# A change to a kernel

A Trainium2 kernel in raw Bass. Each change is traced through the code before it is run; then its result is given, and at the end why.

## The inputs

From the reference program:

~~~python
kernel_name = 'mk_gnn_preln_d2_gnn_r8_53c5c5'
~~~

The reference program's inputs, by name, type and shape:

~~~text
x: float32 [12500, 64]
src: int32 [412500]
dst: int32 [412500]
edge_type_65: int32 [412500]
L1_gnn_W: float32 [2, 65, 64, 64]
L1_gnn_root: float32 [2, 64, 64]
L1_gnn_bias: float32 [2, 64]
L1_gnn_res_W: float32 [2, 64, 64]
L1_gnn_res_b: float32 [2, 64]
~~~

## The kernel

This version passes the check below. Parts that the changes do not touch are left out, as marked.

~~~python
import concourse.bass as bass
from concourse import mybir
from collections import namedtuple
from contextlib import ExitStack
P = 128
W = P // 2
Turn = namedtuple("Turn", "s m n u v y s_half n_half h_half loads gathers then")
class Chain:
    def __init__(self, eng, sem):
        self.eng, self.sem, self.n, self.base = eng, sem, 0, 0
    def __call__(self, ins, wait_alone=None):
        self.n += 1
# ... lines 13 to 18 left out
        self.before, self.per = self.n, per
        self.base, self.n = i * per + self.before, 0
    def leave(self, rounds):
        assert self.n == self.per, (self.n, self.per)
# ... lines 23 to 27 left out
def gnn_kernel(nc, N, E, R, D, x, src, dst, etype, rel_W, root, bias, res_W, res_b,
# ... lines 29 to 32 left out
    S = NB
# ... lines 34 to 36 left out
    NBK = TAILS[-1] + 1
# ... lines 38 to 40 left out
    K = T // J
# ... lines 42 to 45 left out
    CH = -(-(ET + 2 * T) // P)
    ETP = CH * P
    RUN = P + 1
    RX = R + 2
    YW = RX * D
    BANK = 512
    YC = -(-YW // BANK)
# ... lines 53 to 56 left out
    KS = K - 3
    BODY = (1, 0, 1, 1, 1, 1, 0, 1, 1, 1)
    BG, BH = sum(BODY), len(BODY)
    BODIES = (NBK - 5) // (BG + BH)
    LEAVE = NBK - 3 - BODIES * (BG + BH)
    LAST = LEAVE // 2 - (1 - LEAVE // 2 % 2)
    Q = 1 + BODIES * BG + LAST
    NH = NBK - 1 - Q
    ALONE = NH - 1 - BODIES * BH - LAST
    ND = P // 2
    CC = 8
# ... lines 68 to 76 stand in the diff
    assert T == J * K and S % 2 == 0 and NBK * P * RX < 1 << 24
    assert FC * NBK <= BANK and N + OFF < FAR_SRC and Q % 2 == 0 and ALONE in range(4)
    HP_WORDS = NBK * 3 * D // 2
    XTRA = max(2 * GB * P, HP_WORDS + Q * T - 3 * ETP)
    HP0 = 3 * ETP + XTRA - HP_WORDS
    CELLS = (FULL + (1 if REST else 0) + 1) * P
    ctx = ExitStack()
    with ctx:
        def sb(name, shape, dt):
            return ctx.enter_context(nc.sbuf_tensor(name, shape, dt))
# ... lines 87 to 92 left out
                   for l in range(2)]
        key_row = nc.dram_tensor("key_row", [1 + ETP, P], f32, kind="Internal").ap()
        dump = nc.dram_tensor("dump", [P, 2, 16], f32, kind="Internal").ap()
        y_rows = [t.rearrange("(n r) d -> n (r d)", r=RX) for t in y_table]
        x_sb = sb("x_sb", [P, NBK, D], f32)
        edges = sb("edges", [P, 3 * ETP + XTRA], i32)
        src_i = edges[:, 0:ETP]
        extra = edges[:, ETP:ETP + XTRA]
# ... lines 101 to 107 stand in the diff
        onehot = sb("onehot", [P, J, K, W], f32)
        w_raw = sb("w_raw", [P, YW], f32)
        ystage = sb("ystage", [P, 2, SG * BANK], f32)
        w_parts = sb("w_parts", [P, 3, YW], bf16)
        agg_t = sb("agg_t", [P, 2, 2 * P], f32)
        brow = sb("brow", [1, 3 * D], f32)
        ones = sb("ones", [1, P], f32)
        idx_st = sb("idx_st", [P, 2 * J, K], i32)
# ... lines 116 to 141 left out
        nrm = sb("nrm", [P, 4, NE], f32)
# ... lines 143 to 145 left out
        over = sb("over", [P, NH], bf16)
        def flat(t):
            return t[:, :, :].rearrange("p a b -> p (a b)") if len(t.shape) == 3 \
                else t[:, :, :, :].rearrange("p a b c -> p (a b c)")
        w_scr = flat(w_parts).bitcast(f32)
        parts_of = [w_parts[:, :, :],
                    scr[:, 0:3 * YW // 2].bitcast(bf16).rearrange("p (a n) -> p a n", a=3)]
        raw = {"src": w_scr[:, 0:ETP].bitcast(i32), "type": w_sb[:, :].bitcast(i32),
               "dst": scr[:, 0:ETP].bitcast(i32),
               "next": pair_i[:, :], "run": key_col[:, :].bitcast(i32)}
        f_src, f_pair = w_scr[:, 0:ETP], w_sb[:, :]
        f_rel, f_key = scr[:, ETP:2 * ETP], w_raw[:, 0:ETP]
        in_win = flat(rows)[:, 0:ETP // 2].bitcast(bf16)
        ordered = flat(onehot)[:, 0:ETP // 2].bitcast(bf16)
        run_short = flat(ystage)[:, 0:ETP // 2].bitcast(bf16)
        src_lo = key_col[:, 0:ET].bitcast(bf16).rearrange("p (t b) -> p t b", b=2)
        src_hi = pair_i[:, 0:ET].bitcast(bf16).rearrange("p (t b) -> p t b", b=2)
        src_bits = w_raw[:, 0:ETP].bitcast(i32)
        lo_half = w_scr[:, ETP:ETP + ET // K * SIGNS]
        signs_sb = flat(rows)[:, ETP // 2:ETP // 2 + NBK]
        diff = flat(rows)[:, ETP // 2 + P:ETP // 2 + 2 * P]
        hist_oh = flat(ystage).bitcast(bf16)[:, 0:4 * K * P].rearrange("p (a k n) -> p a k n", a=2, k=K)
# ... lines 168 to 173 left out
        same = w_raw[:, KR * P:].bitcast(bf16)[:, 0:KS * 3 * P].rearrange("p (k n) -> p k n", k=KS)
        if ETP >= 2 * KR * P:
# ... lines 176 to 178 left out
        key_b.append(w_raw[:, 0:KR * P])
        HT0 = max(ETP + ET // K * SIGNS, 2 * QB * D)
# ... lines 181 to 183 left out
        def t_buf(n):
            t_at[0] += n
            assert t_at[0] <= 3 * YW // 2
# ... lines 187 to 191 left out
        head_cnt, head_sum = t_buf(NBK), t_buf(P)
        tau = t_buf(NBK).bitcast(i32)
        below_f, start_i = t_buf(GB), t_buf(GB * GROUPS).bitcast(i32)
        node_i, tau_base = upper[:, 0:NBK].bitcast(i32), t_buf(NBK)
        rows_at = extra[:, 0:2 * GB * P].rearrange("p (v k e) -> p v k e", v=2, k=GB)
        head_oh_lo = flat(ystage)[:, 0:CH * P // 2].bitcast(bf16).rearrange("p (c n) -> p c n", c=CH)
        head_oh_hi = flat(ystage)[:, CH * P // 2:CH * (P + NE) // 2].bitcast(bf16)\
            .rearrange("p (c n) -> p c n", c=CH)
# ... lines 200 to 211 stand in the diff
        slot_i, slot_lo, slot_hi = (small[:, k * D:(k + 1) * D].bitcast(i32) for k in (6, 7, 8))
        node_lo = flat(rr)[:, 0:2 * D].bitcast(bf16).rearrange("p (v c b) -> p v c b", v=2, b=2)
        node_hi = flat(rr)[:, 2 * D:4 * D].bitcast(bf16).rearrange("p (v c b) -> p v c b", v=2, b=2)
        RC, OC = J * K * (D + 1), J * K * W
        odd_home = (w_raw[:, :], w_scr, w_scr)
        assert RC + OC <= YW
        def rows_of(l, u):
            if u == 0 or ROOM[l] == J:
# ... lines 220 to 228 left out
        def g_buf(n):
            g_at[0] += n
            return flat(onehot)[:, g_at[0] - n:g_at[0]]
# ... lines 232 to 240 left out
        cells_of = {name: nc.dram_tensor(f"{name}_cells", [CELLS], i32, kind="Internal").ap()
                    for name in ("src", "dst")}
        slot_table = nc.dram_tensor("slot_table", [GROUPS * GB * P, 2 * D], i32, kind="Internal").ap()
        col_table = nc.dram_tensor("col_table", [2, P, ETP], i32, kind="Internal").ap()
# ... lines 245 to 250 left out
        deg_ps = pb("deg_ps")
        hist_ps = [(y_ps[0], y_ps[1]), (signs_ps, deg_ps)]
# ... lines 253 to 277 left out
        g_idx_ready = sem("g_idx_ready")
        g_turned = sem("g_turned")
        g_eq_ready = sem("g_eq_ready")
        g_gathered = [sem(f"g_gathered{k}") for k in range(4)]
        g_rows_ready = sem("g_rows_ready")
        g_summed = sem("g_summed")
        g_new_ready = sem("g_new_ready")
        block_loaded = [sem(f"block_loaded{l}") for l in range(3)]
# ... lines 286 to 292 stand in the diff
        tr_done = sem("tr_done")
        tr_read = sem("tr_read")
        src_read = sem("src_read")
        f_ready = {k: sem(f"{k}_f") for k in ("src", "rel", "key", "pair")}
        key_saved = sem("key_saved")
        hist_ready = sem("hist_ready")
        hist_done = sem("hist_done")
        signs_ready = sem("signs_ready")
# ... lines 301 to 314 left out
        w_ready = [sem(f"w_ready{l}") for l in range(2)]
# ... lines 316 to 337 left out
        HEAD = P - OFF % P
# ... lines 339 to 342 left out
        assert XF + 2 + (XR > 0) == NBK and YG == 3
        def y_cols(c):
            return min(BANK, YW - c * BANK)
        def group_cols(g):
            return min(SG * BANK, YW - g * SG * BANK)
        Y_AFTER = ((), (0, 1), range(2, YG))
        def turns_from(i, s, m, kinds, then):
            out = []
            for k, gathers in enumerate(kinds):
                n = s + m
                out.append(Turn(s=i * BG + s, m=i * BH + m, n=i * (BG + BH) + n, u=s % 2, v=m % 2, y=n % 2,
                                s_half=i * (BG // 2) + s // 2, n_half=i * ((BG + BH) // 2) + n // 2,
                                h_half=i * ((BG + BH) // 2) + (n - 1) // 2, loads=i * (BH // 2) + (m + 1) // 2 + 1,
                                gathers=gathers, then=kinds[k + 1] if k + 1 < len(kinds) else then))
                s, m = s + gathers, m + 1
            return out
        def body_turns(i):
            return turns_from(i, 1, 1, BODY, BODY[0])
        FIRST = turns_from(0, 0, 0, (1,), BODY[0] if BODIES else 1)[0]
        LEAVING = turns_from(0, 1 + BODIES * BG, 1 + BODIES * BH, (1,) + (0,) * ALONE + (1,) * (LAST - 1), 0)
        def spread_root_at(n):
            return 2 * n + 2
# ... lines 365 to 368 left out
        def _(sp):
            def load_weights(l):
                wv = w_raw[:, :].rearrange("d (r k) -> d r k", k=D)
                for half in (0, D):
                    sp.dma_start(wv[half:half + D, 0:R, :], rel_W[l].rearrange("r d k -> d r k"))\
                      .then_inc(w_loaded[l], 16)
                    sp.dma_start(wv[half:half + D, R, :], root[l]).then_inc(w_loaded[l], 16)
                    sp.dma_start(wv[half:half + D, R + 1, :], res_W[l]).then_inc(w_loaded[l], 16)
# ... lines 377 to 393 left out
            for to, of in ((iota_f, iota_row), (pcol, part_col), (tbase, tile_base), (ident, ident_in),
                           (diff, step_diff)):
                sp.dma_start(to if to is diff else to[:, :], of).then_inc(loaded["consts"], 16)
# ... lines 397 to 405 left out
            for name, of in (("src", src), ("dst", dst)):
                to = cells_of[name]
                sp.dma_start(to[0:FULL * P].rearrange("(p c) -> p c", p=P),
                             of[0:FULL * P].rearrange("(p c) -> p c", p=P)).then_inc(cells_saved, 16)
                if REST:
                    sp.dma_start(to[FULL * P:E].rearrange("(p c) -> p c", p=1),
                                 of[FULL * P:E].rearrange("(p c) -> p c", p=1)).then_inc(cells_saved, 16)
                sp.wait_ge(far_filled, 1)
                sp.dma_start(to[E:CELLS].rearrange("(p c) -> p c", p=1), rows_at[0:1, 0, :, :]
# ... lines 415 to 417 left out
            sp.dma_start(key_row[1:1 + ETP, :].rearrange("(c p) e -> p c e", p=P),
                         f_key.rearrange("p (c e) -> p c e", e=P)).then_inc(key_saved, 16)
            sp.dma_start(key_row[0:1, :], f_key[P - 1:P, ETP - P:ETP]).then_inc(key_saved, 16)
            def save_slots(g):
                n = min(GB, NH - g * GB)
                sp.wait_ge(slots_landed[g % 2], 32 * (sum(min(GB, NH - k * GB) for k in range(g % 2, g + 1, 2))))
# ... lines 424 to 431 left out
            def load_keys(m, j):
                of = key_row[m * K:m * K + KR, :] if isinstance(m, int) else key_row[bass.ds(m * K, KR), :]
# ... lines 434 to 438 left out
            def load_rr(l, s, par):
                sp.dma_start(rr[:, par, :], y_rows[l - 1][bass.ds(s * P, P), R * D:YW])\
                  .then_inc(rr_loaded[l][par], 16)
            def save_y(l, s, u, parts=range(YG), at=None):
                at = s if at is None else at
                for g in parts:
                    slot = (YG * u + g) % 2
                    wait_alone(sp, y_read[l], s * YC + min(g * SG + SG, YC) + 1)
                    sp.dma_start(y_rows[l][bass.ds(at * P, P), g * SG * BANK:g * SG * BANK + group_cols(g)],
# ... lines 448 to 454 left out
            with sp.If(in_windows == 1):
                sp.wait_ge(tr_done, 3 * TG)
                sp.wait_ge(key_saved, 32)
                load_weights(0)
                sp.wait_ge(tr_read, 4 * TG)
                for a, of in enumerate((key_col.bitcast(i32), pair_i)):
                    sp.dma_start(col_table[a], of).then_inc(cols_saved, 16)
                for slot in range(2):
                    sp.dma_start(dump[:, slot, :], ystage[:, slot, 0:16]).then_inc(y_saved[0][slot], 16)
                for v in range(2):
# ... lines 465 to 472 stand in the diff
                        load_slots(now.m + 2, now.v)
                    if now is not FIRST:
                        save_y(0, now.n - 1, 1 - now.y, at=now.m + Q)
                    if now.gathers:
                        save_y(0, now.n, now.y, at=now.s)
                sp_turn(FIRST)
                if BODIES:
                    with sp.Fori(0, BODIES) as i:
# ... lines 481 to 486 stand in the diff
                    sp.dma_start(to, col_table[a]).then_inc(cols_back, 16)
                for j in range(J - 1):
                    load_keys(j, j)
                save_y(0, NH + Q - 1, (NH + Q - 1) % 2, at=NH + Q)
                save_y(0, NH + Q, (NH + Q) % 2, at=Q)
                for l in (1, 2):
                    if l < 2:
                        for slot in range(2):
                            sp.dma_start(dump[:, slot, :], ystage[:, slot, 0:16]).then_inc(y_saved[l][slot], 16)
                    if l >= 1:
# ... lines 497 to 499 left out
                        sp.dma_start(rr[:, 0, :], y_rows[l - 1][0:P, R * D:YW]).then_inc(rr_loaded[l][0], 16)
                    if l == 1:
                        sp.wait_ge(w_ready[1], 1)
# ... lines 503 to 526 left out
            with sp.Else():
                sp.wait_ge(key_saved, 32)
                load_weights(0)
# ... lines 530 to 537 left out
                for kind in range(4):
                    def load_edges(t, rows_n):
                        for a, of in enumerate((src, dst, etype)):
                            col_of = of[bass.ds(t * P, rows_n)] if not isinstance(t, int) else \
# ... lines 542 to 557 left out
                    if l >= 1:
                        sp.dma_start(rr[:, 0, :], y_rows[l - 1][0:P, R * D:YW]).then_inc(rr_loaded[l][0], 16)
                    sp.wait_ge(tile_through, kind * (TILES + 1) + TILES + 1)
                    def load_block(s):
                        wait_alone(sp, block_read[l], s + 1)
                        sp.dma_start(g_block, sums_table[kind][bass.ds(s * P, P), :] if not isinstance(s, int)
# ... lines 564 to 580 left out
                    if l < 2:
                        all_y_saved(l)
                        if l == 0:
                            load_weights(1)
                            load_biases(1)
            for b0, b1, finished in ((2, S - 2, S - 1), (S - 2, XF + 2, NBK + 1)):
                sp.wait_ge(h_ready[2], finished)
                at = HEAD + (b0 - 2) * P
                sp.dma_start(out[at:at + (b1 - b0) * P, :].rearrange("(b p) d -> p b d", p=P), x_sb[:, b0:b1, :])\
# ... lines 590 to 595 left out
        def _(pool):
            c0 = FULL // P * P
            for name, value in (("src", NBK * P - OFF), ("dst", -1), ("type", -1), ("next", 1 << 20),
                                ("run", 1 << 20)):
                pool.memset(raw[name][:, (c0 - P if name == "run" else c0):ETP], value).then_inc(fill, 1)
# ... lines 601 to 607 left out
            pool.memset(flat(ystage), 0.0).then_inc(fill, 1)
            pool.memset(ones_col[:, :], 1.0).then_inc(fill, 1)
            pool.memset(flat(agg_t), 0.0).then_inc(fill, 1)
# ... lines 611 to 618 left out
            def nodes_of(g):
                return node_f[:, Q + 1 + g * GB:min(Q + 1 + g * GB + GB, NBK)]
            def members(g):
                return min(GB, NH - g * GB)
            def landed_of(g):
                return sum(members(k) for k in range(g % 2, g + 1, 2))
            def gather_heads(g):
                for k in range(members(g)):
                    b = Q + 1 + g * GB + k
# ... lines 628 to 631 left out
            def find_starts(g):
                n = members(g)
                pool.wait_ge(row_landed[g % 2], 16 * landed_of(g))
                at = rows_at[:, g % 2, 0:n, :]
                at_f = at.bitcast(f32)
                todo(pool.tensor_copy(at_f, at))
# ... lines 638 to 643 left out
                first = tau_base[:, Q + 1 + g * GB:Q + 1 + g * GB + n]
                todo(pool.tensor_tensor(first, first, at_f[:, :, 0:1].rearrange("p k e -> p (k e)"), ALU.add))
                todo(pool.tensor_copy(start_i[:, g * GB:g * GB + n], first))
# ... lines 647 to 675 left out
            pool.memset(flat(rows), 1.0).then_inc(rows_centred, 1)
# ... lines 677 to 679 left out
            with pool.If(in_windows == 1):
                for l in range(3):
# ... lines 682 to 697 left out
                    with pool.Fori(0, S // 2 - 1 if l else Q // 2) as i:
# ... lines 699 to 706 left out
            with pool.Else():
                for kind in range(4):
                    sums, top = (pair_table, NB * P * R - 1) if kind == 0 else (sums_table[kind], NBK * P - 1)
                    def gather(to, table, idx, top=None):
                        more = {} if top is None else {"bounds_check": top, "oob_is_err": False}
                        pool.indirect_dma_start(out=to, out_offset=None, in_=table,
                                                in_offset=bass.IndirectOffsetOnAxis(ap=idx, axis=0), **more)\
                            .then_inc(g_gathered[kind], 16)
                    def add_tile(t):
# ... lines 716 to 721 left out
                        wait_alone(pool, g_new_ready, kind * TILES + t + 1)
# ... lines 723 to 742 left out
        def _(act):
# ... lines 744 to 746 left out
            def turn(a, to):
                for g in range(TG):
# ... lines 749 to 751 left out
                    nc.scalar.activation(to[:, c0:c1], y_ps[n % 2][:, 0:c1 - c0], ACT.Copy)\
# ... lines 753 to 757 left out
            nc.scalar.activation(head_cnt, sums_ps[0][:, 0:NBK], ACT.Copy).then_inc(heads_copied, 1)
            act.wait_ge(heads_summed, 2)
            nc.scalar.activation(head_sum[0:NBK, :], sums_ps[1][0:NBK, 0:P], ACT.Copy).then_inc(heads_copied, 1)
            act.wait_ge(heads_summed, 3)
            nc.scalar.activation(tau, sums_ps[0][:, 0:NBK], ACT.Copy).then_inc(tau_ready, 1)
            nc.scalar.activation(tau_base, sums_ps[0][:, 0:NBK], ACT.Copy, scale=float(P)).then_inc(tau_ready, 1)
# ... lines 764 to 779 left out
            root_of(1, nrm[:, 0, 0:NBK], nrm[:, 0, 0:NBK], bias=eps[:, :])
            root_of(2, nrm[:, 1, 0:NBK], nrm[:, 1, 0:NBK])
            def stage(l, s, u, j):
                q0 = s * T + j * K
                idx = pair_i if l else src_i
                of = idx[:, q0:q0 + K] if isinstance(s, int) else idx[:, bass.ds(q0, K)]
                nc.scalar.activation(idx_of(l, u, j), of, ACT.Copy).then_inc(idx_staged[l], 1)
            def read_sums(l, s, par):
                act.wait_ge(agg_done[l], s * J + ROOM[l])
                act.wait_ge(block_done[l], s + 1)
                nc.scalar.activation(agg_t[0:D + 1, par, :], sums_ps[par][0:D + 1, 0:2 * P], ACT.Copy)\
                  .then_inc(sums_read[l], 1)
            def copy_hT(l, s, v=0):
                act.wait_ge(hT_done[l], s + 1 + 1)
                nc.scalar.activation(hT[:, v, :, :].rearrange("p a n -> p (a n)"), t_ps[:, 0:2 * P], ACT.Copy)\
                  .then_inc(hT_ready[l], 1)
            def emit_y(l, s, u, i, parts=range(YG), copied=False):
                for g in parts:
# ... lines 798 to 801 left out
                    for c in range(g * SG, min(g * SG + SG, YC)):
                        act.wait_ge(y_done[l], s * YC + c + 1)
                        o = (c - g * SG) * BANK
                        nc.scalar.activation(ystage[:, n % 2, o:o + y_cols(c)],
                                             y_ps[c % 2][:, 0:y_cols(c)], ACT.Copy).then_inc(y_read[l], 1)
            act.wait_ge(flag_ready, 1)
            in_windows = act.value_load(flag[0:1, 0:1], min_val=0, max_val=1)
            with act.If(in_windows == 1):
# ... lines 810 to 818 stand in the diff
                    root_of(n, col[:, 2:3], mv[:, 1:2], bias=eps[:, :])
                act.wait_ge(agg_done[0], J)
                for j in range(J):
                    stage(0, 0, 0, j)
                nc.scalar.activation(tick[:, 0:1], eps[:, :], ACT.Copy).then_inc(sums_read[0], 1)
                nc.scalar.activation(col[:, 3:4], eps[:, :], ACT.Copy).then_inc(y_read[0], 1)
                turn(2, key_col)
                turn(3, pair_i)
                def cast_rows():
                    for a in range(3):
                        for n, (b0, b1) in enumerate(block_parts):
                            if a:
                                act.wait_ge(rest_ready, PARTS + (a - 1) * PARTS + n + 1)
                            elif HP0 + b1 * 3 * D // 2 > ETP + XTRA:
                                act.wait_ge(cols_saved, 32)
                            nc.scalar.activation(h_cols[:, b0:b1, a * D:(a + 1) * D], xc[:, b0:b1, :], ACT.Copy)\
                              .then_inc(part_ready, 1)
                def act_turn(now):
                    root = spread_root_at(now.n)
                    if now.gathers:
                        read_sums(0, now.s, 1 - now.u)
                        if not isinstance(now.s, int) or now.s + 1 < Q:
                            for j in range(J):
                                stage(0, now.s + 1, 1 - now.u, j)
                    if now is FIRST:
# ... lines 844 to 856 stand in the diff
                    deg_root(root + (3 if now.gathers else 1))
                    if now is not FIRST:
                        emit_y(0, now.n - 1, 1 - now.y, now.h_half, copied=True)
                    if now.gathers:
                        emit_y(0, now.n, now.y, now.n_half, copied=True)
                act_turn(FIRST)
                if BODIES:
                    with act.Fori(0, BODIES) as i:
# ... lines 865 to 868 left out
                n, root = Q + NH, spread_root_at(Q + NH)
                read_sums(0, Q, 1)
                spread_root(root)
                deg_root(root + 1)
                copy_hT(0, n - 1, (n - 1) % 2)
                spread_root(root + 2)
# ... lines 875 to 877 left out
                for l in (1, 2):
# ... lines 879 to 883 left out
                    nc.scalar.activation(tick[:, l:l + 1], eps[:, :], ACT.Copy).then_inc(sums_read[l], 1)
                    if l < 2:
                        nc.scalar.activation(col[:, 3:4], eps[:, :], ACT.Copy).then_inc(y_read[l], 1)
                    def act_step(i, u, last=False):
                        s = i * 2 + u
                        more = not isinstance(s, int) or s + ahead < S
# ... lines 890 to 911 left out
            with act.Else():
                for l in range(2):
                    nc.scalar.activation(col[:, 3:4], eps[:, :], ACT.Copy).then_inc(y_read[l], 1)
# ... lines 915 to 925 left out
        def _(pe):
# ... lines 927 to 977 left out
            nc.tensor.matmul(block_ps[0:1, 0:NH], ones_col[:, :], over[:, :], start=True, stop=True)\
# ... lines 979 to 1007 left out
            def turn_block(l, s, par, first=True):
                width = D + 1 if l == 0 else D
                pe.wait_ge(sums_read[l], s + 2 if first else s + 1)
                pe.wait_ge(block_read[l], s + 1)
                halves = ([(1 - par, 0)] if first else []) + [(par, P)]
# ... lines 1013 to 1018 left out
            with pe.If(in_windows == 1):
# ... lines 1020 to 1025 left out
                def add_tiles(s, u, j, half, k0, k1):
                    if k0 == 0:
# ... lines 1028 to 1031 left out
                        pe.wait_ge(gathered[0][u][j], half * (16 * K) + 16 * K)
# ... lines 1033 to 1035 left out
                                               onehot_of(0, u)[:, j, k, :], start=False, stop=False)
                    if k1 == K:
                        if j == J - 1:
                            ins = clear_sums(u, D + 1, start=False, stop=True)
                        ins.then_inc(agg_done[0], 1)
                def turn_slots(m):
                    wait_alone(pe, slots_used, m + 1)
                    for half in (0, D):
# ... lines 1044 to 1063 stand in the diff
                    for b in range(b0, b1):
                        ins = nc.tensor.matmul(block_ps[:, 0:3 * D],
                                               counts.rearrange("p (n h) -> p h n", h=NBK)[:, b, :], h_cols[:, b, :],
                                               start=b == 0, stop=b == NBK - 1)
                    if b1 == NBK:
# ... lines 1069 to 1081 stand in the diff
                                    pe.wait_ge(applied_read, m + 1)
                            apply_part(m, NBK * at // parts, NBK * (at + 1) // parts)
                            at += 1
                            if tiles_of and at == parts // 2:
                                add_tiles(*tiles_of)
                THIRDS = [(0, 4), (4, 8), (8, K)] if K > 8 else [(0, 1), (1, 2), (2, K)]
                def pe_turn(now):
                    s, m, n, gathers = now.s, now.m, now.n, now.gathers
                    more, first = not isinstance(m, int) or m + 1 < NH, now is FIRST
                    if first:
                        for j in range(J - 1):
                            add_tiles(s, now.u, j, now.s_half, 0, K)
                        pe.wait_ge(part_ready, 4 * PARTS)
                    else:
                        pe.wait_ge(y_read[0], n * YC - YC + 1)
                    count_chunk(m, 0)
                    pe.wait_ge(applied_read, m + 1)
                    if gathers:
# ... lines 1100 to 1106 stand in the diff
                            if not first:
                                pe.wait_ge(hT_ready[0], n)
                            turn_h(0, n)
                        if gathers and k <= 6 and not first:
                            add_tiles(s, now.u, (k - 1) // 3, now.s_half, *THIRDS[(k - 1) % 3])
                    if gathers:
                        pe.wait_ge(block_read[0], s + 2)
                    if more:
                        turn_slots(m + 1)
                    ys = ([] if first else [(n - 1, 1 - now.y)]) + ([(n, now.y)] if gathers else [])
                    apply_with_y(m, ys, more, (s, now.u, J - 1, now.s_half, 0, K) if gathers else None)
                turn_slots(0)
                pe.wait_ge(tr_read, 4 * TG)
                pe_turn(FIRST)
# ... lines 1121 to 1126 left out
                n = Q + NH
                pe.wait_ge(y_read[0], n * YC - YC + 1)
                pe.wait_ge(applied_read, NH + 1)
                turn_block(0, Q, 0)
# ... lines 1131 to 1136 left out
                for l in (1, 2):
# ... lines 1138 to 1140 left out
                    if l < 2:
                        nc.tensor.transpose(t_ps[:, 0:P], ident_b[:, :], ident_b[:, :]).then_inc(hT_done[l], 1)
                        pe.wait_ge(w_ready[l], 1)
# ... lines 1144 to 1182 left out
            with pe.Else():
                for kind in range(4):
                    cols = D + 1 if kind else 1
                    def add_tile(t):
                        pe.wait_ge(g_idx_ready, kind * TILES + t + 1)
# ... lines 1188 to 1190 left out
                        pe.wait_ge(g_rows_ready, kind * TILES + t + 1)
# ... lines 1192 to 1198 left out
                    if l in (0, 1):
                        pe.wait_ge(w_ready[l], 1)
# ... lines 1201 to 1208 left out
        def _(dve):
# ... lines 1210 to 1240 left out
            for to, of, n in ((head_oh_lo, head_lo, ND), (head_oh_hi, head_hi, NE // 2)):
                ins = V.tensor_tensor(
                    to.rearrange("p c (n b) -> p c n b", b=2),
# ... lines 1244 to 1259 left out
            step(V.tensor_reduce(nrm[:, 2, 0:NBK], x_sb[:, :, :], AX.X, ALU.add))
            step(V.tensor_scalar(nrm[:, 2, 0:NBK], nrm[:, 2, 0:NBK], 1.0 / D, None, ALU.mult))
            for b0, b1 in block_parts:
                V.tensor_tensor(xc[:, b0:b1, :], x_sb[:, b0:b1, :],
                                nrm[:, 2, b0:b1].unsqueeze(2).to_broadcast([P, b1 - b0, D]), ALU.subtract)\
                 .then_inc(xc_ready, 1)
            for n, (b0, b1) in enumerate(block_parts):
                dve.wait_ge(sq_ready, n + 1)
                V.tensor_reduce(nrm[:, 0, b0:b1], sq[:, n % 2, 0:b1 - b0, :], AX.X, ALU.add).then_inc(sq_read, 1)
            dve.wait_ge(sq_read, len(block_parts))
            V.tensor_scalar(nrm[:, 0, 0:NBK], nrm[:, 0, 0:NBK], 1.0 / D, None, ALU.mult).then_inc(sq_in, 1)
# ... lines 1271 to 1288 left out
            V.tensor_scalar_max(nrm[:, 1, 0:NBK], deg_ps[:, 0:NBK], 1.0).then_inc(sq_in, 1)
            dve.wait_ge(sq_out, 2)
            step(V.tensor_tensor(nrm[:, 2, 0:NBK], nrm[:, 0, 0:NBK], nrm[:, 1, 0:NBK], ALU.mult))
            step(V.reciprocal(nrm[:, 3, 0:NBK], nrm[:, 2, 0:NBK]))
            for b0, b1 in block_parts:
                V.scalar_tensor_tensor(xc[:, b0:b1, :], xc[:, b0:b1, :], 0.0,
                                       nrm[:, 3, b0:b1].unsqueeze(2).to_broadcast([P, b1 - b0, D]),
                                       ALU.max, ALU.mult).then_inc(h0_ready, 1)
            dve.wait_ge(over_summed, 1)
            step(V.tensor_reduce(col[0:1, 0:1], block_ps[0:1, 0:NH], AX.X, ALU.add))
# ... lines 1299 to 1306 left out
            def make_onehot(l, q, j):
                dve.wait_ge(agg_done[l], q + 1)
                for k in range(K):
                    at = slice(j * K + k, j * K + k + 1)
                    to = onehot_of(l, s_par[0])[:, j, k, :]
                    if l == 0:
                        ins = V.tensor_scalar(to, iota[:, 0:W], step_rel[:, s_par[0], at], None, ALU.is_equal)
                    else:
                        ins = V.tensor_scalar(to, iota[:, 0:W], step_rel[:, s_par[0], at], step_val[:, s_par[0], at], ALU.is_equal, ALU.mult)
                ins.then_inc(onehot_ready[l], 1)
            def weigh(q, j, s):
                dve.wait_ge(key_loaded[j], s * 16 + 16)
                for k in range(K):
                    at = same[:, k, :] if k < KS else same_more[:, k - KS, :]
                    ins = V.tensor_scalar(at, key_b[j][:, k * P:(k + 3) * P],
# ... lines 1322 to 1336 left out
            def split_w(l):
                dve.wait_ge(w_loaded[l], 16 * 6)
                to = parts_of[l]
                step(V.tensor_copy(to[:, 0, :], w_raw[:, :]))
                step(V.tensor_tensor(w_raw[:, :], w_raw[:, :], to[:, 0, :], ALU.subtract))
                step(V.tensor_copy(to[:, 1, :], w_raw[:, :]))
                step(V.tensor_tensor(to[0:D, 2, :], w_raw[0:D, :], to[0:D, 1, :], ALU.subtract))
                V.tensor_copy(to[D:P, 2, :], to[D:P, 0, :]).then_inc(w_ready[l], 1)
                dve.wait_ge(w_ready[l], 1)
            def finish_block0(s):
                at = s if isinstance(s, int) else None
                xs = x_sb[:, at, :] if at is not None else x_sb[:, bass.ds(s, 1), :].rearrange("p a d -> p (a d)")
# ... lines 1349 to 1362 left out
            def finish_block(l, s, stored=False):
                at = s if isinstance(s, int) else None
                par = s % 2 if at is not None else s_par[0]
# ... lines 1366 to 1371 left out
                dve.wait_ge(rr_loaded[l][par], ((s - par) // 2 if at is not None else s_half[0]) * 16 + 16)
# ... lines 1373 to 1378 left out
                else:
                    xs = x_sb[:, at, :] if at is not None else \
# ... lines 1381 to 1389 left out
            def x_of(at):
                return x_sb[:, at, :] if isinstance(at, int) else x_sb[:, bass.ds(at, 1), :].rearrange("p a d -> p (a d)")
            def ask_deg_root(deg_ap):
                V.tensor_scalar_max(col[:, 0:1], deg_ap, 1.0).then_inc(sq_in, 1)
            def add_to_x(at, root):
                xs = x_of(at)
                dve.wait_ge(sq_out, root)
                step(V.reciprocal(col[:, 1:2], col[:, 1:2]))
                step(V.scalar_tensor_tensor(xs, agg[:, :], col[:, 1:2], xs, ALU.mult, ALU.add), wait_alone)
                step(V.bn_stats(stats[:, :], xs), wait_alone)
                V.bn_aggr(mv[:, :], stats[:, :]).then_inc(sq_in, 1)
            def norm_x(n, at, root):
                dve.wait_ge(sq_out, root)
                step(V.reciprocal(col[:, 2:3], col[:, 2:3]))
                step(V.tensor_scalar(h[:, :], x_of(at), mv[:, 0:1], col[:, 2:3], ALU.subtract, ALU.mult))
                split_h(0, n)
# ... lines 1406 to 1410 left out
            def take_counted(m):
                dve.wait_ge(applied, m + 1)
                V.tensor_reduce(agg[:, :], block_ps[:, 0:3 * D].rearrange("p (a d) -> p d a", a=3), AX.X, ALU.add)\
                 .then_inc(applied_read, 1)
                dve.wait_ge(applied_read, m + 2)
            def match_slots(m, v, loads):
                dve.wait_ge(slots_loaded[v], loads * 16)
                at = m + Q + 1
                step(V.tensor_copy(node_now[:, :], node_f[:, bass.ds(at, 1)]))
                step(V.tensor_scalar(slot_miss, slots_in[:, v, 0, :], node_now[:, :], None, ALU.is_equal, ALU.add,
                                     accum_out=edge_cnt[:, v:v + 1]))
                step(V.tensor_scalar(slot_miss, slot_miss, -float(FAR_SRC), float(FAR_SRC + OFF), ALU.mult, ALU.add))
                V.tensor_tensor(slot_src, slot_miss, slots_in[:, v, 1, :], ALU.add).then_inc(slots_used, 1)
            def split_slots(m, v):
                dve.wait_ge(slots_turned, m + 1)
                V.tensor_copy(slot_i, block_ps[:, 0:D]).then_inc(slots_read, 1)
                dve.wait_ge(slots_read, m + 1)
                step(V.tensor_single_scalar(slot_lo, slot_i, P - 1, ALU.bitwise_and))
                step(V.tensor_single_scalar(slot_hi, slot_i, 7, ALU.arith_shift_right))
# ... lines 1430 to 1445 stand in the diff
            in_windows = dve.value_load(flag[0:1, 0:1], min_val=0, max_val=1)
            with dve.If(in_windows == 1):
                for v in range(2):
                    dve.wait_ge(slots_saved[v], (GROUPS + 1 - v) // 2 * 16)
                V.tensor_copy(col[:, 0:1], eps[:, :]).then_inc(h_ready[0], 1)
                V.tensor_copy(tick[:, 3:4], eps[:, :]).then_inc(block_read[0], 1)
                V.tensor_copy(stats[:, 0:1], eps[:, :]).then_inc(applied_read, 1)
                dve.wait_ge(tr_done, 4 * TG)
                def ahead(m, s, v, u, loads, gathers):
                    match_slots(m, v, loads)
                    split_slots(m, v)
                    if gathers:
# ... lines 1458 to 1491 stand in the diff
                ahead(0, 0, 0, 0, 1, True)
                split_rows()
                split_w(0)
                dve_turn(FIRST)
                if BODIES:
                    with dve.Fori(0, BODIES) as i:
                        step.enter(i, BG * 17 + (BH - BG) * 8 + BH * 7)
                        for now in body_turns(i):
                            dve_turn(now)
# ... lines 1501 to 1507 stand in the diff
                norm_x(Q + NH, Q, spread_root_at(Q + NH) + 2)
                split_w(1)
                dve.wait_ge(cols_back, 32)
                for l in (1, 2):
                    V.tensor_copy(col[:, 0:1], eps[:, :]).then_inc(h_ready[l], 1)
                    V.tensor_copy(tick[:, 3 + l:4 + l], eps[:, :]).then_inc(block_read[l], 1)
                    with dve.Fori(0, S // 2) as i:
                        s_half[0] = i
# ... lines 1516 to 1534 left out
            with dve.Else():
# ... lines 1536 to 1544 left out
                for kind in range(4):
# ... lines 1546 to 1548 left out
                    def add_tile(t):
# ... lines 1550 to 1562 left out
                        V.tensor_copy(g_target_b, g_target.to_broadcast([P, P])).then_inc(g_idx_ready, 1)
# ... lines 1564 to 1574 left out
                        V.tensor_copy(g_rank, eps[:, :]).then_inc(g_rows_ready, 1)
                        dve.wait_ge(g_summed, kind * TILES + t + 1)
                        cols = D + 1 if kind else 1
                        V.tensor_tensor(g_new[:, 0:cols], g_old[:, 0:cols], sums_ps[1][:, 0:cols], ALU.add)\
                         .then_inc(g_new_ready, 1)
# ... lines 1580 to 1627 left out
    N, D = inputs["x"].shape
# ... lines 1629 to 1637 left out
~~~

## The check

Each version is built for the chip and then run in the instruction-level simulator with its race detector on. The run must end, and the outputs must be finite and agree with the reference within bounds. A version can fail by a data race, a semaphore race, a deadlock, NaN or inf, wrong values, a read of memory that it has not written, or a refusal by the build. The simulator fills memory that was never written with NaN and refuses most reads of bytes that still belong to an earlier tile.

## Change 1, to the kernel above

~~~diff
--- before.py
+++ after.py
@@ -68,9 +68,11 @@
     CHUNKS = ND // CC
     FILLS = 2 * CHUNKS
     FC = CC // 2
-    RING = 4
+    NEAR = 4
     NE = NBK + NBK % 2
-    EVICTS = 2 * FILLS
+    BY_DVE = ((1, 1),)
+    DVE_EVICTS = len(BY_DVE) * CHUNKS
+    ACT_EVICTS = 2 * FILLS - DVE_EVICTS
     GB = 4
     GROUPS = -(-NH // GB)
     FAR_SRC = 1 << 14
@@ -101,7 +103,7 @@
         pair_i = edges[:, ETP + XTRA:2 * ETP + XTRA]
         key_col = edges[:, 2 * ETP + XTRA:3 * ETP + XTRA].bitcast(f32)
         dst_rel = sb("dst_rel", [P, ETP], f32)
-        w_room = sb("w_room", [P, max(ETP, RING * CC * P // 2 + (RING - 1) * CC * NE // 2)], f32)
+        w_room = sb("w_room", [P, max(ETP, NEAR * CC * P // 2 + (NEAR - 1) * CC * NE // 2)], f32)
         w_sb = w_room[:, 0:ETP]
         scr = sb("scr", [P, max(2 * ETP, NBK * (D + 1), NBK * P // 2, 3 * YW // 2)], f32)
         rows = sb("rows", [P, J, K, D + 1], f32)
@@ -200,12 +202,19 @@
         assert CH * (P + NE) // 2 <= 2 * SG * BANK
         h_cols = edges[:, HP0:HP0 + HP_WORDS].bitcast(bf16).rearrange("p (h c) -> p h c", c=3 * D)
         counts = scr[:, 0:NBK * P // 2].bitcast(bf16)
-        lo_oh = [w_room[:, r * CC * P // 2:(r + 1) * CC * P // 2].bitcast(bf16)
-                 .rearrange("p (k n) -> p k n", k=CC) for r in range(RING)]
-        hi_at = RING * CC * P // 2
-        hi_oh = [(w_room[:, hi_at + r * CC * NE // 2:hi_at + (r + 1) * CC * NE // 2] if r < RING - 1 else
-                  nrm[:, :, :].rearrange("p a b -> p (a b)")).bitcast(bf16)
-                 .rearrange("p (k n) -> p k n", k=CC) for r in range(RING)]
+        LO_WORDS, HI_WORDS = CC * P // 2, CC * NE // 2
+        far_at = (CHUNKS - NEAR) * LO_WORDS
+        lo_rooms = [w_room[:, r * LO_WORDS:(r + 1) * LO_WORDS] for r in range(NEAR)] + \
+                   [w_raw[:, r * LO_WORDS:(r + 1) * LO_WORDS] for r in range(CHUNKS - NEAR)]
+        hi_rooms = [w_room[:, NEAR * LO_WORDS + r * HI_WORDS:NEAR * LO_WORDS + (r + 1) * HI_WORDS]
+                    for r in range(NEAR - 1)] + [flat(nrm)] + \
+                   [w_raw[:, far_at + r * HI_WORDS:far_at + (r + 1) * HI_WORDS] for r in range(CHUNKS - NEAR)]
+        assert (CHUNKS - NEAR) * (LO_WORDS + HI_WORDS) <= YW and 4 * NE == HI_WORDS
+        lo_oh = [room.bitcast(bf16).rearrange("p (k n) -> p k n", k=CC) for room in lo_rooms]
+        hi_oh = [room.bitcast(bf16).rearrange("p (k n) -> p k n", k=CC) for room in hi_rooms]
+        def counts_at(half, f):
+            at = half * ND + f * FC
+            return counts[:, at * NBK:(at + FC) * NBK]
         small = flat(same_more).bitcast(f32)
         slots_in = small[:, 0:4 * D].bitcast(i32).rearrange("p (v a d) -> p v a d", v=2, a=2)
         slot_miss, slot_src = small[:, 4 * D:5 * D], small[:, 5 * D:6 * D]
@@ -286,7 +295,7 @@
         slots_loaded, slots_used = edges_loaded[0:2], padded
         slots_turned, slots_read = g_turned, g_idx_ready
         hist_oh_ready, hist_put = g_eq_ready, g_summed
-        hist_by_act = g_rows_ready
+        hist_by_act, hist_by_dve = g_rows_ready, g_new_ready
         applied, applied_read = tile_through, sums_zeroed
         cols_back = sums_saved[0]
         ident_ready = sem("ident_ready")
@@ -465,8 +474,6 @@
                     sp.wait_ge(slots_saved[v], (GROUPS + 1 - v) // 2 * 16)
                 for m in range(2):
                     load_slots(m, m)
-                sp.wait_ge(w_ready[0], 1)
-                load_weights(1)
                 def sp_turn(now):
                     if not isinstance(now.m, int) or now.m + 2 < NH:
                         wait_alone(sp, slots_used, now.m + 1)
@@ -481,6 +488,9 @@
                         for now in body_turns(i):
                             sp_turn(now)
                 for now in LEAVING:
+                    if now.m == NH - 1:
+                        sp.wait_ge(hist_put, NH * FILLS)
+                        load_weights(1)
                     sp_turn(now)
                 sp.wait_ge(applied, NH)
                 for a, to in enumerate((key_col.bitcast(i32), pair_i)):
@@ -810,9 +820,9 @@
                 def read_back(m, f):
                     act.wait_ge(hist_put, m * FILLS + f + 1)
                     for half in range(2):
-                        nc.scalar.activation(
-                            counts[:, (half * ND + f * FC) * NBK:(half * ND + f * FC + FC) * NBK],
-                            hist_ps[f % 2][half][:, 0:FC * NBK], ACT.Copy).then_inc(hist_by_act, 1)
+                        if (f % 2, half) not in BY_DVE:
+                            nc.scalar.activation(counts_at(half, f), hist_ps[f % 2][half][:, 0:FC * NBK], ACT.Copy)\
+                              .then_inc(hist_by_act, 1)
                 def deg_root(n):
                     root_of(n, col[:, 1:2], col[:, 0:1])
                 def spread_root(n):
@@ -844,13 +854,13 @@
                         cast_rows()
                     for f in range(FILLS):
                         read_back(now.m, f)
-                        if f == 1 and now is not FIRST:
+                        if f == 3 and now is not FIRST:
                             spread_root(root)
-                        if f == 3 and now.gathers:
+                        if f == 5 and now.gathers:
                             deg_root(root + 1)
-                        if f == 5 and now is not FIRST:
+                        if f == 9 and now is not FIRST:
                             copy_hT(0, now.n - 1, 1 - now.y)
-                        if f == 7 and now.gathers:
+                        if f == 9 and now.gathers:
                             spread_root(root + 2)
                         if f == 13 and now.gathers:
                             copy_hT(0, now.n, now.y)
@@ -1044,20 +1054,21 @@
                         ins = nc.tensor.matmul(block_ps[half:half + D, 0:D], slot_src[half:half + D, :],
                                                ident[half:half + D, half:half + D], start=True, stop=True)
                     ins.then_inc(slots_turned, 1)
+                def act_evicts(f):
+                    return (f + 1) * 2 - (f + 1) // 2 * len(BY_DVE)
                 def count_chunk(m, k):
                     pe.wait_ge(hist_oh_ready, m * CHUNKS + k + 1)
                     for e in range(2):
                         f = 2 * k + e
-                        n = m * FILLS + f
-                        if isinstance(n, int) and n < 2:
-                            pass
-                        elif f >= 2:
-                            pe.wait_ge(hist_by_act, m * EVICTS + 2 * (f - 1))
+                        if k:
+                            pe.wait_ge(hist_by_act, m * ACT_EVICTS + act_evicts(f - 2))
+                            if e:
+                                pe.wait_ge(hist_by_dve, m * DVE_EVICTS + k * len(BY_DVE))
                         for c in range(FC):
                             for half in range(2):
                                 ins = nc.tensor.matmul(hist_ps[e][half][:, c * NBK:(c + 1) * NBK],
-                                                       lo_oh[k % RING][half * D:half * D + D, e * FC + c, :],
-                                                       hi_oh[k % RING][half * D:half * D + D, e * FC + c, 0:NBK],
+                                                       lo_oh[k][half * D:half * D + D, e * FC + c, :],
+                                                       hi_oh[k][half * D:half * D + D, e * FC + c, 0:NBK],
                                                        start=True, stop=True)
                         ins.then_inc(hist_put, 1)
                 def apply_part(m, b0, b1):
@@ -1069,13 +1080,14 @@
                         ins.then_inc(applied, 1)
                 def apply_with_y(m, ys, more, tiles_of=None):
                     parts, at = len(ys) * YC, 0
-                    pe.wait_ge(hist_by_act, m * EVICTS + EVICTS - 2)
+                    pe.wait_ge(hist_by_act, m * ACT_EVICTS + act_evicts(FILLS - 2))
                     for n, v in ys:
                         pe.wait_ge(hT_ready[0], n + 1)
                         for c in range(YC):
                             transform_chunk(0, n, c, v)
                             if at == 0:
-                                pe.wait_ge(hist_by_act, m * EVICTS + EVICTS)
+                                pe.wait_ge(hist_by_act, m * ACT_EVICTS + ACT_EVICTS)
+                                pe.wait_ge(hist_by_dve, m * DVE_EVICTS + DVE_EVICTS)
                                 if more:
                                     pe.wait_ge(slots_read, m + 2)
                                 else:
@@ -1100,7 +1112,7 @@
                         turn_block(0, s, now.u)
                     for k in range(1, CHUNKS):
                         count_chunk(m, k)
-                        if k == 3 and not first:
+                        if k == 4 and not first:
                             pe.wait_ge(hT_ready[0], n - 1)
                             turn_h(0, n - 1)
                         if k == 6 and gathers:
@@ -1430,16 +1442,19 @@
                 step(V.tensor_copy(node_lo[:, v, :, :], slot_lo.unsqueeze(2).to_broadcast([P, D, 2])))
                 step(V.tensor_copy(node_hi[:, v, :, :], slot_hi.unsqueeze(2).to_broadcast([P, D, 2])))
             def chunk_onehots(m, v, k):
-                if k >= RING:
-                    dve.wait_ge(hist_put, m * FILLS + 2 * (k - RING) + 2)
-                elif not isinstance(m, int) or m:
-                    dve.wait_ge(hist_put, m * FILLS - FILLS + 2 * (k + CHUNKS - RING) + 2)
+                if not isinstance(m, int) or m:
+                    dve.wait_ge(hist_put, m * FILLS - FILLS + 2 * k + 2)
                 for to, of, n in ((lo_oh, node_lo, ND), (hi_oh, node_hi, NE // 2)):
                     ins = V.tensor_tensor(
-                        to[k % RING].rearrange("p k (n b) -> p k n b", b=2),
+                        to[k].rearrange("p k (n b) -> p k n b", b=2),
                         iota[:, 0:2 * n].rearrange("p (n b) -> p n b", b=2).unsqueeze(1).to_broadcast([P, CC, n, 2]),
                         of[:, v, k * CC:(k + 1) * CC, :].unsqueeze(2).to_broadcast([P, CC, n, 2]), ALU.is_equal)
                 ins.then_inc(hist_oh_ready, 1)
+            def evict(m, k):
+                dve.wait_ge(hist_put, m * FILLS + 2 * k + 2)
+                for e, half in BY_DVE:
+                    V.tensor_copy(counts_at(half, 2 * k + e), hist_ps[e][half][:, 0:FC * NBK])\
+                     .then_inc(hist_by_dve, 1)
             s_par, s_half = [0], [None]
             n_before = step.n
             dve.wait_ge(flag_ready, 1)
@@ -1458,34 +1473,42 @@
                         s_par[0] = u
                         take_step(0, s, u)
                         make_onehot(0, s * J, 0)
-                    for k in range(RING):
+                    for k in range(NEAR):
                         chunk_onehots(m, v, k)
                     if gathers:
                         make_onehot(0, s * J + 1, 1)
                         make_onehot(0, s * J + 2, 2)
-                def finish_counted(now, chunk):
-                    take_counted(now.m - 1)
-                    add_to_x(now.m + Q, spread_root_at(now.n) - 1)
-                    if chunk:
-                        chunk_onehots(now.m, now.v, RING)
-                    norm_x(now.n - 1, now.m + Q, spread_root_at(now.n))
+                    if not isinstance(m, int) or m:
+                        far_onehots(m, v)
+                def far_onehots(m, v):
+                    for k in range(NEAR, CHUNKS):
+                        chunk_onehots(m, v, k)
                 def dve_turn(now):
-                    s, m, v, root = now.s, now.m, now.v, spread_root_at(now.n)
+                    s, m, v, n, gathers = now.s, now.m, now.v, now.n, now.gathers
+                    root = spread_root_at(n)
                     if now is FIRST:
-                        chunk_onehots(m, v, RING)
+                        far_onehots(m, v)
+                        evict(m, 0)
+                        evict(m, 1)
                     else:
-                        finish_counted(now, True)
-                    if now.gathers:
+                        take_counted(m - 1)
+                        evict(m, 0)
+                        add_to_x(m + Q, root - 1)
+                        evict(m, 1)
+                    if gathers:
                         take_gathered(s)
                         ask_deg_root(edge_cnt[:, 2:3])
-                    chunk_onehots(m, v, RING + 1)
-                    if now.gathers:
+                    evict(m, 2)
+                    if now is not FIRST:
+                        norm_x(n - 1, m + Q, root)
+                    evict(m, 3)
+                    if gathers:
                         add_to_x(s, root + 1)
-                    chunk_onehots(m, v, RING + 2)
-                    if now.gathers:
-                        norm_x(now.n, s, root + 2)
-                    for k in range(RING + 3, CHUNKS):
-                        chunk_onehots(m, v, k)
+                    evict(m, 4)
+                    if gathers:
+                        norm_x(n, s, root + 2)
+                    for k in range(5, CHUNKS):
+                        evict(m, k)
                     ask_deg_root(edge_cnt[:, v:v + 1])
                     if not isinstance(m, int) or m + 1 < NH:
                         ahead(m + 1, s + now.gathers, 1 - v, (now.u + now.gathers) % 2, now.loads, now.then)
@@ -1501,7 +1524,9 @@
                         step.leave(BODIES)
                 for now in LEAVING:
                     dve_turn(now)
-                finish_counted(turns_from(0, Q, NH, (1,), 0)[0], False)
+                take_counted(NH - 1)
+                add_to_x(NH + Q, spread_root_at(Q + NH) - 1)
+                norm_x(Q + NH - 1, NH + Q, spread_root_at(Q + NH))
                 take_gathered(Q)
                 ask_deg_root(edge_cnt[:, 2:3])
                 add_to_x(Q, spread_root_at(Q + NH) + 1)
~~~

### Trace

1. Hunks in order.
   - Constants: `RING` becomes `NEAR = 4`. `EVICTS` becomes `DVE_EVICTS` and `ACT_EVICTS`, with `BY_DVE = ((1, 1),)`.
   - `w_room`: same formula under the new name.
   - One-hot rooms: eight instead of a ring of four. Rooms 4 to 7 lie in `w_raw`. `counts_at` is new.
   - Semaphores: `hist_by_dve = g_new_ready`.
   - SP: the early `load_weights(1)` and its `w_ready[0]` wait go. The load moves to turn `NH - 1`, behind `hist_put`.
   - ACT: `read_back` skips the DVE's share, and the root and `copy_hT` slots move to f = 3, 5, 9, 9.
   - PE: new eviction counts, direct `lo_oh[k]`/`hi_oh[k]`, and `turn_h(n-1)` at k = 4.
   - DVE: all eight chunks are built ahead, `evict` copies `hist_ps[1][1]` to `counts`, and the order inside the turn changes.
   - DVE tail: `finish_counted` is written out.

2. Constants. ND = 64 and CC = 8, so CHUNKS = 8, FILLS = 16, FC = 4, DVE_EVICTS = 8, ACT_EVICTS = 24. `act_evicts` gives f=0: 2, f=1: 3, f=2: 5, f=3: 6, f=14: 30-7 = 23, f=15: 32-8 = 24. ACT does two copies on an even fill and one on an odd fill, so the running totals 2, 3, 5, 6 match. It closes on `if (f % 2, half) not in BY_DVE`.

3. Rooms. LO_WORDS = 512 and HI_WORDS = 4·NE. Near hi rooms 0 to 2 fill `w_room` and room 3 is `flat(nrm)`, exactly 4·NE words. The far rooms need 2048 + 16·NE words of `w_raw`, with lo at 0 to 2047 and hi from `far_at` = 2048. Is YW that large? `(CHUNKS - NEAR) * (LO_WORDS + HI_WORDS) <= YW` asserts it. The sum is not formed here. `RC + OC <= YW` means T·129 ≤ YW, and `assert ... YG == 3` excludes a small YW. No new tile is allocated.

4. Who else holds `w_raw` in layer 0? In the old version layer 1's weights lay there from `w_ready[0]` until `split_w(1)`, so nothing else could use it during the layer 0 turns; `odd_home[0]`, `key_b` and `same` therefore cannot be live then. For FIRST, `ahead(0, ...)` has m = 0 and skips `far_onehots`. `split_w(0)` then reads `w_raw` under `step` waits and ends with `dve.wait_ge(w_ready[l], 1)`. `far_onehots` in `dve_turn(FIRST)` follows it. No write lands on weights still being read.

5. The moved load. `sp.wait_ge(hist_put, NH * FILLS)` passes after the last fill of turn NH-1. The Trainium skill's TensorE page says matmuls complete in program order, so every read of the far rooms is done, and the DVE writes precede those through `hist_oh_ready`. The six DMAs give the 96 that `split_w(1)` awaits. The last m in LEAVING is 1 + BODIES·BH + LAST + ALONE - 1 = NH-1, so the load is reached.
   Could holding SP hang the turn? `load_slots(now.m + 2)` for m = NH-1 was issued at m = NH-3. The saves of turn NH-2 were issued by its own `sp_turn`. ACT's `emit_y` of turn NH-1 comes after all its read-backs, hence after the fills. Nothing the last fills need sits behind the wait.

6. PSUM reuse. Chunk k, e=1 rewrites `deg_ps` (`hist_ps[1][1]`). PE waits `hist_by_dve >= m*8 + k`. At m=0, k=1 that is 1, met by `evict(0, 0)`; at k=7 it is 7, met by `evict(0, 6)`. The next turn's k=0 has no wait, but `apply_with_y` waited for m*8+8 and m*24+24 in the turn before. Every turn has at least one entry in `ys`: FIRST has n, the others n-1. While DVE reads `deg_ps`, ACT may read `signs_ps` and PE write `y_ps`; these are other banks. The first transform needs `y_ps` free, and 23 includes both copies of fill 14.

7. `counts`. `evict` is a `tensor_copy` from fp32 PSUM to bf16 SBUF, one PSUM input, which is legal. `apply_part` reads follow both eviction waits. Overwriting in m+1 needs hist_put of m+1, issued by PE after the applies of m. In turn 0, could DVE overwrite something in `scr` that ACT's `cast_rows` still reads? PE waits `part_ready` at 4·PARTS before fill 0, and `cast_rows` increments it. The other increments are in lines left out; on the printed lines the whole cast precedes.

8. Handshakes of a middle gathering turn, with base counts dropped.
   - DVE `take_counted` frees PE's `applied_read`. `evict 0` needs hist_put 2, which chunk 0 gives.
   - `add_to_x(m+Q, root-1)` needs the previous turn's final `deg_root`, which ACT issues before its `emit_y`.
   - `evict 1` needs 4: chunk 1 waits for ACT's fills 0 and 1 and for `evict 0`.
   - ACT stops at f=3 for sq_in = root, already posted by `add_to_x`.
   - `take_gathered` needs `turn_block`, issued before chunk 1.
   - ACT at f=5 needs root+1, posted by `ask_deg_root` before `evict 2`.
   - `norm_x(n-1)` needs sq_out = root, from f=3. PE's chunk 4 waits `evict 3`, which follows it, so `turn_h(n-1)` finds its input.

9. Second half of that turn. DVE `add_to_x(s, root+1)` needs ACT's f=5, then posts root+2. ACT at f=9 runs `copy_hT(n-1)`, needing `turn_h(n-1)` after chunk 4, then `spread_root(root+2)`. PE's chunk 5 needs ACT's read-backs of 8 and 9, which precede those blocks, and `evict 4`. DVE `norm_x(n)` waits for root+2, then goes to `evict 5`. PE `turn_h(n)` after chunk 6 has both inputs. ACT f=13 waits for it, having already read back fill 13. No cycle.

10. `ahead`. For m+1, chunk k waits hist_put ≥ m*16+2k+2, already met since `evict(m, 7)` waited for m*16+16. `make_onehot` waits on tile J-1, which PE adds inside apply. Apply needs `slots_read`, made by `split_slots` earlier in `ahead`; it does not need the far one-hots. hist_oh_ready rises in order 0 to 7 in each turn.

11. Shared scratch under the new order. `take_gathered` now precedes `norm_x(n-1)`. `agg` was consumed by the stepped `add_to_x(m+Q)`; `mv` is rewritten only by `add_to_x(s)`, after `norm_x(n-1)`; `col[:, 2:3]` is rewritten by root+2, later still. The body of `take_gathered` is left out, but its visible role touches neither. Root numbers keep their order. `step` counts per turn are unchanged because `evict` uses no `step`, so `step.leave` holds.

12. Semaphore sharing. `g_new_ready` is otherwise incremented and waited on only in the Else branch, so no foreign increment can meet `hist_by_dve`. The tail calls equal the old `finish_counted` with m = NH, n = Q+NH.

13. Weighing. No ordering fault appears. The riskiest new access is the far one-hots in `w_raw` against layer 1's weights, closed by `sp.wait_ge(hist_put, NH * FILLS)`. What remains is the YW assertion, which is not evaluated here, and the left-out body of `take_gathered`. The forecast is a pass.

Verdict before the run: it passes the check (chance of passing: 85 in 100).

### Result

The version passed the check. It also gave the right result on a Trainium2 chip.

## Why change 1 passed

A near version failed with a data race:

~~~text
PsumBankConflict: PSUM bank conflict (core 0): DVE READ(deg_ps) and the earlier PE WRITE(deg_ps) both use PSUM bank 7, partitions 0-31, and nothing orders them: the earlier instruction is PE instruction #3460 and engine DVE is only synchronized with PE instructions through #3442.
Prior Instruction I-7745 :  PE Matmult out=[dt.float32@deg_ps_set+297:[[512, 128], [1, 99]]] in=[dt.bfloat16@w_room_set+431580:[[6656, 64], [1, 99]], dt.bfloat16@w_room_set+427904:[[6656, 64], [1, 128]]] start_tensor_calc=True stop_tensor_calc=True tile_size=(64, 128) tile_position=(64, 0)  update:S[g_summed]++1
[cut]
~~~

From that version to this one:

~~~diff
--- before.py
+++ after.py
@@ -296,5 +296,5 @@
         slots_turned, slots_read = g_turned, g_idx_ready
         hist_oh_ready, hist_put = g_eq_ready, g_summed
-        hist_by_act, hist_by_dve = g_rows_ready, g_idx_ready
+        hist_by_act, hist_by_dve = g_rows_ready, g_new_ready
         applied, applied_read = tile_through, sums_zeroed
         cols_back = sums_saved[0]
~~~

The place most easily broken is the semaphore chosen for the DVE's evictions. PE may rewrite `deg_ps` (`hist_ps[1][1]`) only after `pe.wait_ge(hist_by_dve, m * DVE_EVICTS + k * len(BY_DVE))`. That count means something only if nothing else that its value does not allow for increments the semaphore in the same branch. `hist_by_act, hist_by_dve = g_rows_ready, g_new_ready` keeps it so: the other printed uses of `g_new_ready` are in the Else branch.

The near version used `g_idx_ready`, which `slots_turned, slots_read = g_turned, g_idx_ready` already names. `split_slots` increments it once per turn. In turn 0 it therefore stands at 1 before `evict(0, 0)`, and the wait of chunk 1, value 1, is already met.

The message's PE operands fit this. Removing 64·6656 from 427904 leaves 1920 = 1·1024 + 7·128; 431580 leaves 5596 = 4096 + 800 + 700; the output offset is 297 = 3·99. That is chunk 1, its last matmul into `deg_ps`, carrying `S[g_summed]++1`. The DVE read is likely `evict` of chunk 0, whose `hist_put` wait covers only chunk 0; the message cuts the reader off. The rule, from the code: a counting wait protects a buffer only if its value allows for every increment counted that is not the event awaited. The PSUM page adds that such a bank overlap is an error on the chip.

The trace in hindsight. Steps 6 and 12 decided it: step 6 recounts the `deg_ps` handshake, and step 12 says no "foreign increment can meet `hist_by_dve`", which is exactly what failed in the near version. Step 8's "already posted" is too strong: of the DVE's evictions the fill of f=3 waits only for `evict` 0, which comes before `add_to_x`, so ACT may arrive first; its wait still ends, because that `add_to_x` needs nothing from ACT's f=3 or later. Step 3 left the `YW` assertion open; the successful build settles it, and the near message's width 99 gives NBK = 99, NE = 100, so 3648 words are needed. Step 7 (`part_ready`) and step 11 (the body of `take_gathered`) rested on left-out lines; the race-free run with right values settles them for this input.

To carry over. When a change adds a counted handshake on an aliased semaphore, list every name bound to that semaphore and every increment live in the same branch, then test the first wait's value against the foreign increments already made.
